# A change to a kernel

A Trainium2 kernel in raw Bass. Each change is traced through the code before it is run; then its result is given, and at the end why.

## The inputs

From the reference program:

~~~python
kernel_name = 'mk_perceiver_d1_seqx_r2_c8b27d'
~~~

The reference program's inputs, by name, type and shape:

~~~text
x: float32 [1, 512, 512]
ctx_1024: float32 [1, 8192, 512]
fside_BxSxS2_0: float32 [1, 512, 8192]
L0_xattn_Wq: float32 [512, 512]
L0_xattn_bq: float32 [512]
L0_xattn_Wk: float32 [512, 512]
L0_xattn_bk: float32 [512]
L0_xattn_Wv: float32 [512, 512]
L0_xattn_bv: float32 [512]
L0_xattn_beta_risk: float32 []
L0_xattn_beta_prio: float32 []
L0_xattn_beta_impl: float32 []
L0_attn_W_qkv: float32 [1536, 512]
L0_attn_b_qkv: float32 [1536]
L0_ffn_gate_w: float32 [8, 512]
L0_ffn_experts_gate_up: float32 [8, 1408, 512]
L0_ffn_experts_down: float32 [8, 512, 704]
L0_ffn_shared_gate_w: float32 [1408, 512]
L0_ffn_shared_up_w: float32 [1408, 512]
L0_ffn_shared_down_w: float32 [512, 1408]
L0_ffn_shared_expert_gate_w: float32 [1, 512]
~~~

## The kernel

This version passes the check below. Parts that the changes do not touch are left out, as marked.

~~~python
import itertools
from contextlib import ExitStack
import concourse.bass as bass
from concourse import mybir
F32 = mybir.dt.float32
F32R = mybir.dt.float32r
ALU = mybir.AluOpType
ACT = mybir.ActivationFunctionType
AX_X = mybir.AxisListType.X
P = 128
D = 512
S = 512
T = 8192
KC = D // P
ST = S // P
# ... lines 16 to 19 left out
SH = 11
LEAD = 8
CH = 3
WIDE = (256, 256, 192)
HALF = NI - 5 * P
MORE = 7
NU = E + MORE
RAW = 6
EPS = 1e-5
SCALE = float(D) ** -0.5
NEG = -1.0e30
HL = 3
LATE = 4 * KC
LATE_FROM = 16
EARLY = 48
KEY = 6
GROUP = 4
AHEAD = 2
WARM = 8
WARM3 = (1, 3)
R2 = 4
# ... lines 41 to 46 stand in the diff
    with ExitStack() as scope:
        KB = 1024
        base = 16512
        def at(name, shape, dt, kb):
            return nc.alloc_sbuf_tensor_at(name, shape, dt, offset=base + int(kb * KB))
        def sem(name):
            return scope.enter_context(nc.semaphore(name))
# ... lines 54 to 62 left out
        mv = at("mv", [P, ST, 2], F32, 10.25)
        std = at("std", [P, ST], F32, 10.3125)
        rstd = at("rstd", [P, ST], F32, 10.34375)
        beta = at("beta", [P, 1], F32, 10.375)
        mcol = at("mcol", [P, ST], F32, 10.40625)
        nbias = at("nbias", [P, ST], F32, 10.4375)
        rowsum = at("rowsum", [P, ST], F32, 10.46875)
        rinv = at("rinv", [P, ST], F32, 10.5)
        betas = at("betas", [P, 3], F32, 10.53125)
        lg = at("lg", [P, ST, E + 1], F32, 10.5625)
# ... lines 73 to 79 stand in the diff
        first_row = at("first_row", [P, E], F32, 11.84375)
        extra_row = at("extra_row", [P, E], F32, 11.875)
        home_s = at("home_s", [P, 1], mybir.dt.int32, 11.90625)
        gate_col = at("gate_col", [P, ST], F32, 10.90625)
        mcol_hi = at("mcol_hi", [P, ST], F32R, 10.9375)
        mcol_lo = at("mcol_lo", [P, ST], F32R, 10.96875)
        qk_hi = at("qk_hi", [P, KC, S], F32R, 12)
# ... lines 87 to 95 left out
        d_hi = [at(f"d_hi{s}", [P, 2, D], F32R, kb) for s, kb in enumerate((64, 12))]
        d_lo = [at(f"d_lo{s}", [P, 2, D], F32R, kb) for s, kb in enumerate((20, 24))]
        p32 = [at(f"p32{s}", [P, 2, S], F32, kb) for s, kb in enumerate((32, 40))]
        p_hi = [at(f"p_hi{s}", [P, 2, S], F32R, kb) for s, kb in enumerate((36, 44))]
        p_lo = [at(f"p_lo{s}", [P, 2, S], F32R, kb) for s, kb in enumerate((16, 68))]
# ... lines 101 to 146 left out
        bqkv_b = at("bqkv_b", [P, D], F32, 198)
        w_hi = [at(f"w_hi{s}", [P, 3, D], F32R, kb) for s, kb in enumerate((160, 24, 36))]
        w_lo = [at(f"w_lo{s}", [P, 3, D], F32R, kb) for s, kb in enumerate((166, 30, 42))]
        h_hi = at("h_hi", [P, 2, S], F32R, 48)
        h_lo = at("h_lo", [P, 2, S], F32R, 52)
        gated = at("gated", [P, 2, S], F32, 56)
        hid32 = at("hid32", [P, 2, S], F32, 60)
# ... lines 154 to 169 stand in the diff
        hid_e = at("hid_e", [P, CH, 2 * P], F32, 60)
        hh_e = at("hh_e", [P, CH, 2 * P], F32R, 48)
        hl_e = at("hl_e", [P, CH, 2 * P], F32R, 52)
        cmp_gt = at("cmp_gt", [P, ST, E * E], F32, 64)
        cmp_ge = at("cmp_ge", [P, ST, E * E], F32, 65)
        slot_row = at("slot_row", [P, P], F32, 68)
        chosen = at("chosen", [P, 2, ST, E], F32, 68.5)
# ... lines 177 to 181 left out
        token_col = at("token_col", [P, ST], F32, 71)
# ... lines 183 to 185 left out
        extra_from = at("extra_from", [P, E], F32, 151.3125)
        rank_of = at("rank_of", [P, CH, E], F32, 151.34375)
        hot_e = at("hot_e", [P, MORE, E], F32, 151.4375)
        which32 = at("which32", [P, MORE], F32, 151.65625)
        which = at("which", [P, MORE], mybir.dt.int32, 151.6875)
        last_expert = at("last_expert", [P, 1], mybir.dt.int32, 11.625)
        last32 = at("last32", [P, 1], F32, 11.65625)
# ... lines 193 to 201 stand in the diff
        ones16 = at("ones16", [P, P], mybir.dt.bfloat16, 204.25)
        taken16 = at("taken16", [P, ST, E], mybir.dt.bfloat16, 204.5)
# ... lines 204 to 213 stand in the diff
        def gate_bank(n):
            return (n + (n >= LEAD)) % 2
        key_loaded = sem("key_loaded")
        weights_loaded = [sem(f"weights_loaded{k}") for k in range(KC)]
        wv_loaded, wqkv_loaded, bqkv_loaded, out_stored = sem("wv_loaded"), sem("wqkv_loaded"), sem("bqkv_loaded"), sem("out_stored")
        x_loaded = [sem(f"x_loaded{st}") for st in range(ST)]
        ring1_full = [sem(f"ring1_full{s}") for s in range(U)]
        ring2_full = [sem(f"ring2_full{s}") for s in range(R2)]
        raw_full = [sem(f"raw_full{s}") for s in range(RAW)]
# ... lines 223 to 241 left out
        sum_psum, cT_even, cT_odd, o_psum = sem("sum_psum"), sem("cT_even"), sem("cT_odd"), sem("o_psum")
        sum_read = sem("sum_read")
        qkv_psum, qk2_ready, v_ready = sem("qkv_psum"), sem("qk2_ready"), sem("v_ready")
        qk2_lo_ready, v_hi_ready, v_lo_ready, pT_lo_ready = sem("qk2_lo_ready"), sem("v_hi_ready"), sem("v_lo_ready"), sem("pT_lo_ready")
        scale_ready, logitT_psum, lgT_ready = sem("scale_ready"), sem("logitT_psum"), sem("lgT_ready")
        sc_psum, nbias_ready, probs_ready, pT_psum, pT_ready, y_psum = sem("sc_psum"), sem("nbias_ready"), sem("probs_ready"), sem("pT_psum"), sem("pT_ready"), sem("y_psum")
        logit_psum, logit_ready, gexp_ready = sem("logit_psum"), sem("logit_ready"), sem("gexp_ready")
# ... lines 249 to 255 stand in the diff
        dn_last_ready = sem("dn_last_ready")
        y_ready, y_stored = sem("y_ready"), sem("y_stored")
        met_loaded = [sem(f"met_loaded{st}") for st in range(ST)]
        turned_psum, xg_hi_ready, xg_lo_ready = sem("turned_psum"), sem("xg_hi_ready"), sem("xg_lo_ready")
        home_ready = sem("home_ready")
        up_psum, silu_e_done, prod_e_done, hT_psum, hh_ready, hl_ready = sem("up_psum"), sem("silu_e_done"), sem("prod_e_done"), sem("hT_psum"), sem("hh_ready"), sem("hl_ready")
        y_psum_e, out_psum, added, met_added = sem("y_psum_e"), sem("out_psum"), sem("added"), sem("met_added")
        down_hi_ready, down_lo_ready = sem("down_hi_ready"), sem("down_lo_ready")
# ... lines 264 to 270 left out
        def _(sp):
# ... lines 272 to 288 left out
            sp.dma_start(betas[:, :], betas_in.to_broadcast([P, 3])).then_inc(key_loaded, 16)
            sp.dma_start(bv_b[:, :], bv_in.to_broadcast([P, D])).then_inc(late_small, 16)
            sp.dma_start(gate[:, :, :], gate_in).then_inc(late_small, 16)
            def load_first(s):
                sp.dma_start(ring1[:, s, :, :], stream1[s]).then_inc(ring1_full[s], 16)
            sp.dma_start(bq_b[:, :], bq_in.to_broadcast([P, D])).then_inc(bias_parts, 16)
            sp.dma_start(wk_t[:, :, :], wk_t_in).then_inc(bias_parts, 16)
            for s in range(U):
                sp.dma_start(ring1[:, s, :, :], stream1[s]).then_inc(ring1_full[s], 16)
            def refill1(first, last):
                with sp.Fori(first, last) as g:
# ... lines 300 to 312 stand in the diff
            refill1(1, 3)
            sp.wait_ge(bias_terms, KC + 1)
            sp.dma_start(key_bias_row.rearrange("o (p k) -> p (o k)", p=P), bk_wq[:, :]).then_inc(key_loaded, 16)
            refill1(3, 4)
            sp.wait_ge(key_loaded, 80)
            sp.dma_start(bk_row[:, :], key_bias_row.to_broadcast([P, D])).then_inc(key_loaded, 16)
            refill1(4, 8)
# ... lines 320 to 322 left out
            def refill2(first, last):
                with sp.Fori(first, last) as g:
# ... lines 325 to 335 left out
            for n in range(RAW):
# ... lines 337 to 340 left out
                sp.dma_start(raw_u[c][:, :, :], up_in[expert_ * 2 + c] if c < 2 else up_last_in[expert_]).then_inc(up_full[c], 16)
            def load_down(u, expert_, c, first=False):
                if not first:
                    if c < 2:
                        sp.wait_ge(dn_lo_ready, u * 2 + (c + 1 - 2))
                    else:
                        sp.wait_ge(dn_last_ready, u)
# ... lines 348 to 361 stand in the diff
            sp.wait_ge(qkv_psum, ST + 2 * KC)
            for c in range(CH):
                load_up(0, 0, c, first=True)
            for c in range(CH):
                load_down(0, 0, c, first=True)
            for n in range(RAW, SH):
                sp.wait_ge(down_lo_ready, n - RAW + 1)
                sp.dma_start(raw[:, n % RAW, :, :], shared_in[n]).then_inc(raw_full[n % RAW], 16)
# ... lines 370 to 377 stand in the diff
            extra = sp.value_load(more[0:1, 0:1], min_val=0, max_val=MORE)
            for m in range(MORE):
                with sp.If(extra > m):
                    before_ = E - 1 if m == 0 else sp.value_load(which[0:1, m - 1:m], min_val=0, max_val=E - 1)
                    load_unit(E + m, sp.value_load(which[0:1, m:m + 1], min_val=0, max_val=E - 1), before_)
            load_down(extra + (E - 1), sp.value_load(last_expert[0:1, 0:1], min_val=0, max_val=E - 1), 2)
            sp.wait_ge(y_stored, (extra + E) * 16)
# ... lines 385 to 388 left out
            for st in range(0, ST, 2):
                sp.wait_ge(added, ST + st + 1)
                sp.dma_start(out[st * P:(st + 1) * P, :], x[:, st, :]).then_inc(out_stored, 16)
            sp.wait_ge(added, ST + 5)
# ... lines 393 to 395 left out
        def _(pool):
# ... lines 397 to 413 left out
            pool.memset(blank[:, :], 0.0).then_inc(consts_ready, 1)
# ... lines 415 to 439 left out
            def low_parts(n, slot, w_slot_):
                pool.wait_ge(whi_ready, n + 1)
                pool.tensor_tensor(w_lo[w_slot_][:, 0:2, :], raw[:, slot, 0:2, :], w_hi[w_slot_][:, 0:2, :].bitcast(F32),
                                   ALU.subtract).then_inc(wlo_ready, 1)
                pool.wait_ge(down_hi_ready, n + 1)
                pool.tensor_tensor(w_lo[w_slot_][:, 2, :], raw[:, slot, 2, :], w_hi[w_slot_][:, 2, :].bitcast(F32),
                                   ALU.subtract).then_inc(down_lo_ready, 1)
            low_parts(0, 0, 0)
            pool.wait_ge(y_psum, ST)
            pool.iota(slot_row[:, :], pattern=[[1, P]], base=0, channel_multiplier=0,
# ... lines 450 to 508 stand in the diff
            act.dma_start(wq[:, 0, P:D], wq_in[:, 0, P:D]).then_inc(query_rest_loaded, 16)
            for k in range(1, 3):
                act.dma_start(wk[:, k, :], wk_in[:, k, :]).then_inc(weights_loaded[k], 16)
            def root(n, i, st):
                act.wait_ge(var_ready, (n - 1) * ST + i + 1)
                act.activation(std[:, st:st + 1], mv[:, st, 1:2], ACT.Sqrt, bias=eps[:, :]).then_inc(std_ready, 1)
            def evacuate_lnT(n, i, st, to, bank):
                cut = slice(st * P, (st + 1) * P)
                act.wait_ge(lnT_psum, (n - 1) * ST + i + 1)
                turned = ps[:, bank + st, :].rearrange("p (k c) -> p k c", k=KC)
# ... lines 519 to 522 left out
            def normal(n, i, st):
                act.wait_ge(scale_ready, (n - 1) * ST + i + 1 - (2 if n > 1 else 0) - (1 if n == 3 and i >= 2 else 0))
                to = ln_a[:, st, :] if n == 1 else ln[:, st, :] if n == 2 else rows_n[:, st, 0:D]
# ... lines 526 to 576 left out
            def probabilities(g, s):
                act.wait_ge(summed, g * R2 + (s + 1))
                act.wait_ge(shifted, g * R2 + (s + 1))
                act.activation(p32[s % 2][:, :, :], att[:, bass.ds((g * R2 + s) * 2, 2), :], ACT.Exp).then_inc(exp_done, 1)
# ... lines 581 to 587 left out
            def shift_rows(n, to, bank):
                act.wait_ge(maxb_psum, n)
                act.activation(to[:, :], ps[:, bank, :], ACT.Copy).then_inc(shift_ready, 1)
# ... lines 591 to 639 left out
            act.dma_start(bqkv_b[:, :], bqkv_in.to_broadcast([P, D])).then_inc(bqkv_loaded, 16)
# ... lines 641 to 662 left out
            def shared_sides_high(n):
                slot, w = n % RAW, n % HL
                act.wait_ge(down_done, n + (1 - HL + CREDIT))
                act.wait_ge(raw_full[slot], 16 * (n // RAW + 1))
                act.activation(w_hi[w][:, 0:2, :], raw[:, slot, 0:2, :], ACT.Copy).then_inc(whi_ready, 1)
            def shared_down_high(n):
                slot, w = n % RAW, n % HL
                act.activation(w_hi[w][:, 2, :], raw[:, slot, 2, :], ACT.Copy).then_inc(down_hi_ready, 1)
            def silu(n):
                act.wait_ge(g_psum, n + 1)
                act.wait_ge(prod_done, n + (1 - 2 + CREDIT))
                act.activation(gated[:, n % 2, :], ps[:, gate_bank(n), :], ACT.Silu).then_inc(silu_done, 1)
            def up_high(u, c):
                act.wait_ge(up_full[c], u * 16 + 16)
                act.activation(wu_hi[c][:, :, :], raw_u[c][:, :, :], ACT.Copy).then_inc(up_hi_ready, 1)
# ... lines 678 to 680 left out
            def silu_e(u, c):
                act.wait_ge(up_psum, u * CH + (c + 1))
                act.activation(gated_e[:, c, 0:WIDE[c]], ps[:, c % 2, 0:WIDE[c]], ACT.Silu).then_inc(silu_e_done, 1)
# ... lines 684 to 686 left out
            def keep(u, first=False):
# ... lines 688 to 690 left out
                act.activation(y_out[:, :], ps[:, 2, :], ACT.Copy).then_inc(y_ready, 1)
            def gathered_high(u, bank=6):
                act.wait_ge(turned_psum, u + 1)
                act.activation(xg_hi[:, :, :].rearrange("p k c -> p (k c)"), ps[:, bank, :],
                               ACT.Copy).then_inc(xg_hi_ready, 1)
            def unit(u, first=False, second=False, last=False):
                silu_e(u, 0)
                down_high(u, 1)
                if not first:
# ... lines 700 to 705 stand in the diff
                    act.wait_ge(y_psum_e, u * CH)
                down_high(u, 2)
                silu_e(u, 2)
                hidden_high(u, 1)
                if not last:
                    gathered_high(u + 1)
                    up_high(u + 1, 1)
                    hidden_high(u, 2)
                    up_high(u + 1, 2)
# ... lines 715 to 718 left out
            shared_sides_high(0)
            shared_down_high(0)
            for n, i in enumerate(DOWN):
# ... lines 722 to 726 left out
            shared_sides_high(1)
            evacuate_pT(ST - 2, DOWN[ST - 2])
            shared_down_high(1)
# ... lines 730 to 737 left out
                normal(3, n, DOWN[n])
            for n in range(2, ST):
                evacuate_lnT(3, n, DOWN[n], l_hi, 4)
            act.wait_ge(logitT_psum, 1)
            act.activation(lgT[0:2 * (E + 1), :], ps[0:2 * (E + 1), 7, :], ACT.Copy).then_inc(lgT_ready, 1)
            act.wait_ge(logit_ready, 1)
            act.activation(ex[:, :, 0:E], lg[:, :, 0:E], ACT.Exp).then_inc(gexp_ready, 1)
# ... lines 745 to 771 stand in the diff
                silu(n)
            act.wait_ge(added, ST + 2)
            act.dma_start(out[P:2 * P, :], x[:, 1, :]).then_inc(out_stored, 16)
            act.wait_ge(added, ST + 4)
            act.dma_start(out[3 * P:S, 0:D // 2], x[:, 3, 0:D // 2]).then_inc(out_stored, 16)
        @block.tensor
        def _(pe):
# ... lines 779 to 781 left out
            def turn_ln(n, i, st, src, bank):
                pe.wait_ge(ln_ready, (n - 1) * ST + i + 1)
                for k in range(KC):
                    mm = pe.transpose(ps[:, bank + st, k * P:(k + 1) * P], src[:, st, k * P:(k + 1) * P],
                                      ident[:, :])
                mm.then_inc(lnT_psum, 1)
            def product(bank, width, lhs, rhs, terms):
                for k in range(terms):
                    mm = pe.matmul(ps[:, bank, 0:width], lhs(k), rhs(k), start=(k == 0), stop=(k == terms - 1))
                return mm
            def split_product(bank, width, lhs, rhs, terms, term_ready=None):
                for k in range(terms):
# ... lines 794 to 796 left out
                    pe.matmul(ps[:, bank, 0:width], lh, rh, start=(k == 0), stop=False)
                    pe.matmul(ps[:, bank, 0:width], lh, rl, start=False, stop=False)
                    mm = pe.matmul(ps[:, bank, 0:width], ll, rh, start=False, stop=(k == terms - 1))
# ... lines 800 to 802 left out
            def keep_warm(n, bank):
                for _ in range(n):
                    pe.matmul(ps[:, bank, 0:P], ones[:, :], ones[:, :], start=True, stop=True)
# ... lines 806 to 901 left out
            def turn_maximum(tiles, bank):
                pe.wait_ge(max_done, tiles + 1)
                for q in range(ST):
                    mm = pe.transpose(ps[:, bank, q * P:(q + 1) * P], runmax[:, q * P:(q + 1) * P], ident[:, :])
# ... lines 906 to 912 left out
            def spread_late():
                pe.wait_ge(diag_ready, 2)
                pe.wait_ge(consts_ready, 5)
                for q in range(ST):
                    to = ps[:, 1, q * P:(q + 1) * P]
                    pe.matmul(to, mcol_hi[:, q:q + 1].to_broadcast([P, P]), ident_r[:, :], start=True, stop=False)
                    mm = pe.matmul(to, mcol_lo[:, q:q + 1].to_broadcast([P, P]), ident_r[:, :], start=False, stop=True)
# ... lines 920 to 1021 left out
            for n, i in enumerate(DOWN):
# ... lines 1023 to 1037 left out
            for n, i in enumerate(DOWN):
# ... lines 1039 to 1043 left out
            def side_high(n, part, bank, cols, opening):
                for k in range(KC):
                    for w in (w_hi, w_lo):
                        pe.matmul(ps[:, bank, cols], w[n][:, part, k * P:(k + 1) * P], l_hi[:, k, cols],
                                  start=(opening and k == 0 and w is w_hi), stop=False, skip_group_check=True)
            def side_begun(n, part, bank):
# ... lines 1050 to 1052 left out
                side_high(n, part, bank, first_half, True)
            def side_ended(n, part, bank, done):
                side_high(n, part, bank, second_half, False)
                for k in range(KC):
                    mm = pe.matmul(ps[:, bank, :], w_hi[n][:, part, k * P:(k + 1) * P], l_lo[:, k, :],
                                   start=False, stop=(k == KC - 1), skip_group_check=True)
                mm.then_inc(done, 1)
            turn_ln(3, 0, DOWN[0], rows_n, 4)
            keep_warm(WARM3[0], 0)
            turn_ln(3, 1, DOWN[1], rows_n, 4)
# ... lines 1063 to 1065 left out
            turn_ln(3, 2, DOWN[2], rows_n, 4)
            side_begun(1, 0, 1)
            turn_ln(3, 3, DOWN[3], rows_n, 4)
# ... lines 1069 to 1088 left out
            def side_shared(n, part, bank, done):
                split_product(bank, S, lambda k: tuple(w[n % HL][:, part, k * P:(k + 1) * P] for w in (w_hi, w_lo)),
                              lambda k: both(l_hi, l_lo, k, 0, S), KC).then_inc(done, 1)
            def up_shared(n, kept=None):
                wait_split(n)
                side_shared(n, 0, gate_bank(n), g_psum)
                if kept is not None:
                    pe.wait_ge(y_ready, kept + 1)
                side_shared(n, 1, 2 + gate_bank(n), u_psum)
            def down_shared(n):
                pe.wait_ge(h_ready, n + 1)
                pe.wait_ge(down_hi_ready, n + 1)
                pe.wait_ge(down_lo_ready, n + 1)
                for st in range(ST):
                    hi, lo = (h[:, n % 2, st * P:(st + 1) * P] for h in (h_hi, h_lo))
                    for a, b in ((hi, w_hi), (hi, w_lo), (lo, w_hi)):
                        mm = pe.matmul(ps[:, 4 + st, :], a, b[n % HL][:, 2, :],
                                       start=(n in (0, LEAD) and a is hi and b is w_hi), stop=False, skip_group_check=True)
                    if n == SH - 1:
                        mm.then_inc(out_psum, 1)
                if n < SH - 1:
                    mm.then_inc(down_done, 1)
            def up(u, c):
                pe.wait_ge(xg_lo_ready, u + 1)
                pe.wait_ge(up_lo_ready, u * CH + (c + 1))
                out_ = ps[:, c % 2, 0:2 * WIDE[c]]
                for k in range(KC):
                    pe.matmul(out_, xg_hi[:, k, :], wu_hi[c][:, k, :], start=(k == 0), stop=False)
                    pe.matmul(out_, xg_hi[:, k, :], wu_lo[c][:, k, :], start=False, stop=False)
                    mm = pe.matmul(out_, xg_lo[:, k, :], wu_hi[c][:, k, :], start=False, stop=(k == KC - 1))
# ... lines 1119 to 1125 left out
            def down(u, c):
# ... lines 1127 to 1131 left out
                for t in range(2 if c < 2 else 1):
                    hi, lo = (h[:, c, t * P:(t + 1) * P] for h in (hh_e, hl_e))
                    for i, (a, b) in enumerate(((hi, wd_hi), (hi, wd_lo), (lo, wd_hi))):
# ... lines 1135 to 1139 left out
            def turn_gathered(u, bank=6):
                pe.wait_ge(xg_full, u * 16 + 16)
                for k in range(KC):
                    mm = pe.transpose(ps[:, bank, k * P:(k + 1) * P], xgn[:, k * P:(k + 1) * P], ident[:, :])
                mm.then_inc(turned_psum, 1)
            def unit(u, first=False, last=False):
                if not first:
                    pe.wait_ge(prod_e_done, u * CH)
                up(u, 0)
# ... lines 1149 to 1157 stand in the diff
                turn_hidden(u, 1)
                if not first:
                    pe.wait_ge(y_ready, u)
                down(u, 0)
                turn_hidden(u, 2)
                down(u, 1)
            def count_places():
# ... lines 1165 to 1180 left out
            for n in range(LEAD):
                if 1 <= n < LEAD - 1:
                    up_shared(n + 1)
                if n == LEAD - 2:
                    pe.wait_ge(prod_done, LEAD - 1 + CREDIT)
                    turn_gathered(0, bank=gate_bank(n))
                down_shared(n)
            unit(0, first=True)
            pe.wait_ge(more_ready, 1)
            final = pe.value_load(more[0:1, 0:1], min_val=0, max_val=MORE) + (E - 1)
            with pe.Fori(1, final) as e:
                unit(e)
            unit(final, last=True)
            wait_split(LEAD)
            side_shared(LEAD, 0, gate_bank(LEAD), g_psum)
            down(final, 2)
            side_shared(LEAD, 1, 2 + gate_bank(LEAD), u_psum)
            for n in range(LEAD, SH):
                if n < SH - 1:
                    up_shared(n + 1, kept=final if n == LEAD else None)
                down_shared(n)
        @block.vector
        def _(dve):
# ... lines 1204 to 1208 left out
            def moments(st):
                step(dve.bn_stats(stats[:, st, :], x[:, st, :]))
                dve.bn_aggr(mv[:, st, :], stats[:, st, :]).then_inc(var_ready, 1)
# ... lines 1212 to 1215 left out
            def low_lnT(n, i, st, hi, lo, bank):
                cut = slice(st * P, (st + 1) * P)
                dve.wait_ge(lnT_ready, (n - 1) * ST + i + 1)
                turned = ps[:, bank + st, :].rearrange("p (k c) -> p k c", k=KC)
                dve.tensor_tensor(lo[:, :, cut], turned, hi[:, :, cut].bitcast(F32),
                                  ALU.subtract).then_inc(lnT_lo_ready, 1)
            def scales(n, i, st):
                dve.wait_ge(std_ready, (n - 1) * ST + i + 1)
                step(dve.reciprocal(rstd[:, st:st + 1], std[:, st:st + 1]))
                dve.tensor_scalar(nmr[:, st:st + 1], mv[:, st, 0:1], rstd[:, st:st + 1], -1.0, ALU.mult,
                                  ALU.mult).then_inc(scale_ready, 1)
            def normalize(st):
                dve.wait_ge(std_ready, st + 1)
                step(dve.reciprocal(rstd[:, st:st + 1], std[:, st:st + 1]))
                dve.tensor_scalar(ln_a[:, st, :], x[:, st, :], mv[:, st, 0:1], rstd[:, st:st + 1],
# ... lines 1231 to 1301 left out
            def shift_columns(n, bank):
                dve.wait_ge(maxT_psum, n)
                step(dve.tensor_reduce(mcol[:, :], ps[:, bank, :].rearrange("p (q c) -> p q c", q=ST), AX_X, ALU.max))
                step(dve.tensor_tensor(rowsum[:, :], mcol[:, :], nbias[:, :], ALU.add))
                step(dve.tensor_tensor(mcol[:, :], nbias[:, :], rowsum[:, :], ALU.subtract))
            def diagonal(to, of):
                return dve.tensor_tensor(to[:, :, :], ident[:, :].unsqueeze(1).to_broadcast([P, ST, P]),
                                         of.unsqueeze(2).to_broadcast([P, ST, P]), ALU.mult)
# ... lines 1310 to 1314 left out
            def shift_pair(rows, by):
                dve.tensor_tensor(rows, rows, by[:, :].unsqueeze(1).to_broadcast([P, 2, S]),
# ... lines 1317 to 1393 left out
            dve.tensor_tensor(expsum[:, :, :], expsum[:, :, :], factor[:, :].unsqueeze(1).to_broadcast([P, 2, S]),
# ... lines 1395 to 1406 left out
            with dve.Fori(2, LATE_FROM // R2) as g:
                for s in range(R2):
                    lows(g, s)
                    shift_pair(att[:, bass.ds((g * R2 + (s + AHEAD)) * 2, 2), :], shift_b)
            with dve.Fori(LATE_FROM // R2, CT // 2 // R2 - 1) as g:
                for s in range(R2):
                    lows(g, s)
                    shift_pair(att[:, bass.ds((g * R2 + (s + AHEAD)) * 2, 2), :], shift_b)
# ... lines 1415 to 1485 left out
            for n, i in enumerate(DOWN):
# ... lines 1487 to 1500 left out
            self_attended(0, DOWN[0])
            moments(DOWN[0])
            turned_low(2, DOWN[2])
            scales(3, 0, DOWN[0])
            self_attended(1, DOWN[1])
            moments(DOWN[1])
            turned_low(3, DOWN[3])
# ... lines 1508 to 1514 stand in the diff
            self_attended(3, DOWN[3])
            scales(3, 2, DOWN[2])
            moments(DOWN[3])
            scales(3, 3, DOWN[3])
            for n in range(ST):
                low_lnT(3, n, DOWN[n], l_hi, l_lo, 4)
            dve.wait_ge(logit_psum, 1)
# ... lines 1522 to 1526 left out
            step(dve.tensor_tensor(le, le, mcol[:, :].unsqueeze(2).to_broadcast([P, ST, E]), ALU.subtract))
            dve.sem_inc(logit_ready, 1)
            other = le.unsqueeze(2).to_broadcast([P, ST, E, E])
            own = le.unsqueeze(3).to_broadcast([P, ST, E, E])
# ... lines 1531 to 1534 left out
            step(dve.tensor_tensor(cmp_ge[:, :, :], cmp_ge[:, :, :],
                                   lower[:, :].unsqueeze(1).to_broadcast([P, ST, E * E]), ALU.mult))
# ... lines 1537 to 1539 left out
            def hidden(n):
                p = n % 2
                up_ = ps[:, 2 + gate_bank(n), :]
# ... lines 1543 to 1550 left out
            def token_weights():
# ... lines 1552 to 1556 left out
                step(dve.tensor_tensor(wn[:, :, 0:E], ex[:, :, 0:E], rinv[:, :].unsqueeze(2).to_broadcast([P, ST, E]),
                                       ALU.mult))
            def extra_units():
                dve.wait_ge(iota_ready, 2)
                for b in range(CH):
                    ins = dve.tensor_scalar(over[:, b, :], counts[:, ST * E:(ST + 1) * E], float((b + 1) * P), None, ALU.is_gt)
                step(ins)
                step(dve.tensor_reduce(extra_of[:, :], over[:, :, :].rearrange("p b e -> p e b"), AX_X, ALU.add))
                step(dve.tensor_reduce(most[:, :], extra_of[:, :], AX_X, ALU.add))
                earlier = cmp_gt[:, 0, :].rearrange("p (e j) -> p e j", j=E)
                low = lower[:, :].rearrange("p (e j) -> p e j", j=E)
                step(dve.tensor_tensor(earlier, low, extra_of[:, :].unsqueeze(1).to_broadcast([P, E, E]), ALU.mult))
                step(dve.tensor_reduce(extra_from[:, :], earlier, AX_X, ALU.add))
            def further_units():
                dve.tensor_copy(more[:, :], most[:, :])
                step(dve.tensor_tensor(rank_of[:, :, :], extra_from[:, :].unsqueeze(1).to_broadcast([P, CH, E]),
                                       slot_row[:, 0:CH].unsqueeze(2).to_broadcast([P, CH, E]), ALU.add))
                for m in range(MORE):
                    ins = dve.scalar_tensor_tensor(out=hot[:, m, :, :], in0=rank_of[:, :, :], scalar=float(m),
# ... lines 1576 to 1578 left out
                step(dve.tensor_tensor(which_e[:, :, :], hot_e[:, :, :],
                                       slot_row[:, 0:E].unsqueeze(1).to_broadcast([P, MORE, E]), ALU.mult))
                step(dve.tensor_reduce(which32[:, :], which_e[:, :, :], AX_X, ALU.add))
                step(dve.tensor_copy(which[:, :], which32[:, :]))
                dve.tensor_scalar(no_more[:, :], most[:, :], 0.0, float(E - 1), ALU.is_equal, ALU.mult)
                step(dve.tensor_scalar(last_m[:, :], most[:, :], 1.0, None, ALU.subtract))
# ... lines 1585 to 1588 left out
                dve.sem_inc(more_ready, 1)
            def slot_rows():
                in_unit = counts[:, 0:ST * E].rearrange("p (t e) -> p t e", e=E)
                dve.tensor_scalar(first_row[:, :], slot_row[:, 0:E], float(P), None, ALU.mult)
                dve.tensor_scalar(extra_row[:, :], extra_from[:, :], float(P), float(P * (E - 1)), ALU.mult, ALU.add)
                step(dve.tensor_scalar(in_extra[:, :, :], in_unit, float(P), None, ALU.is_ge))
                step(dve.tensor_tensor(extra_row[:, :], extra_row[:, :], first_row[:, :], ALU.subtract))
                dve.tensor_tensor(row_by[:, :, :], in_unit, first_row[:, :].unsqueeze(1).to_broadcast([P, ST, E]), ALU.add)
                step(dve.tensor_tensor(in_extra[:, :, :], in_extra[:, :, :],
                                       extra_row[:, :].unsqueeze(1).to_broadcast([P, ST, E]), ALU.mult))
                step(dve.tensor_tensor(row_by[:, :, :], row_by[:, :, :], in_extra[:, :, :], ALU.add))
                for c in range(2):
                    dve.scalar_tensor_tensor(out=carried[:, c, :, :], in0=rank[:, :, :], scalar=float(c),
                                             in1=wn[:, :, :], op0=ALU.is_equal, op1=ALU.mult)
                    ins = dve.scalar_tensor_tensor(out=chosen[:, c, :, :], in0=rank[:, :, :], scalar=float(c),
                                                   in1=row_by[:, :, :], op0=ALU.is_equal, op1=ALU.mult)
                step(ins)
# ... lines 1606 to 1614 stand in the diff
                                  ALU.subtract).then_inc(up_lo_ready, 1)
            def up_low_half(u, c, second):
                k = slice(KC // 2, KC) if second else slice(0, KC // 2)
                if not second:
                    dve.wait_ge(up_hi_ready, u * CH + (c + 1))
                ins = dve.tensor_tensor(wu_lo[c][:, k, :], raw_u[c][:, k, :], wu_hi[c][:, k, :].bitcast(F32), ALU.subtract)
                if second:
# ... lines 1622 to 1626 left out
            def gathered_low(u, bank=6):
                dve.wait_ge(xg_hi_ready, u + 1)
                dve.tensor_tensor(xg_lo[:, :, :].rearrange("p k c -> p (k c)"), ps[:, bank, :],
                                  xg_hi[:, :, :].bitcast(F32).rearrange("p k c -> p (k c)"),
                                  ALU.subtract).then_inc(xg_lo_ready, 1)
            def product_e(u, c):
                dve.wait_ge(silu_e_done, u * CH + (c + 1))
                w = WIDE[c]
# ... lines 1635 to 1648 left out
            def add_met(st):
                dve.wait_ge(met_loaded[st], 32)
                for c in range(2):
                    if c:
                        dve.wait_ge(met_added, 2 * st + 1)
                    dve.scalar_tensor_tensor(out=x[:, st, :], in0=met[:, c, st, :], scalar=weight_of[:, c, st:st + 1],
                                             in1=x[:, st, :], op0=ALU.mult, op1=ALU.add).then_inc(met_added, 1)
            def add_shared(st, part=slice(0, D)):
                dve.scalar_tensor_tensor(out=x[:, st, part], in0=ps[:, 4 + st, part], scalar=gate_col[:, st:st + 1],
                                         in1=x[:, st, part], op0=ALU.mult, op1=ALU.add).then_inc(added, 1)
# ... lines 1659 to 1665 stand in the diff
                if not last:
                    up_low_half(u + 1, 0, False)
                product_e(u, 1)
                hidden_low(u, 0)
                if not last:
                    up_low_half(u + 1, 0, True)
                product_e(u, 2)
                hidden_low(u, 1)
                if not last:
# ... lines 1675 to 1678 left out
                    up_low(u + 1, 2)
# ... lines 1680 to 1682 left out
            for n in range(LEAD):
                hidden(n)
                if n == 0:
                    dve.wait_ge(place_psum, 1)
                    step(dve.tensor_copy(counts[:, :], ps[:, 5, 0:(ST + 1) * E]))
                    dve.sem_inc(counts_read, 1)
                    token_weights()
                if n == 1:
                    extra_units()
                if n == 2:
# ... lines 1693 to 1704 stand in the diff
            final = dve.value_load(more[0:1, 0:1], min_val=0, max_val=MORE) + (E - 1)
            with dve.Fori(1, final) as e:
                unit(e)
            unit(final, last=True)
            hidden(LEAD)
            hidden(LEAD + 1)
            for st in range(ST):
                add_met(st)
            hidden(SH - 1)
# ... lines 1714 to 1718 left out
def kernel(x, ctx_1024, fside_BxSxS2_0, L0_xattn_Wq, L0_xattn_bq, L0_xattn_Wk, L0_xattn_bk, L0_xattn_Wv, L0_xattn_bv,
# ... lines 1720 to 1743 left out
    up = np.stack([sides(0, WIDE[0]), sides(WIDE[0], WIDE[1])], axis=1)
    down = np.concatenate([dn, dn[:, 5 * P:]], axis=1).reshape(E, CH, 2, P, D).transpose(0, 1, 3, 2, 4)
    b_qkv = np.asarray(L0_attn_b_qkv)
    given = {
# ... lines 1748 to 1761 left out
        "up_in": up.reshape(2 * E, P, KC, 2 * WIDE[0]),
        "up_last_in": sides(2 * WIDE[0], WIDE[2]),
# ... lines 1764 to 1772 left out
    args = {name: nc.dram_tensor(name, a.shape, mybir.dt.from_np(a.dtype), kind="ExternalInput").ap()
            for name, a in given.items()}
    result = nc.dram_tensor("result", (S, D), F32, kind="ExternalOutput").ap()
# ... lines 1776 to 1778 left out
~~~

## The check

Each version is built for the chip and then run in the instruction-level simulator with its race detector on. The run must end, and the outputs must be finite and agree with the reference within bounds. A version can fail by a data race, a semaphore race, a deadlock, NaN or inf, wrong values, a read of memory that it has not written, or a refusal by the build. The simulator fills memory that was never written with NaN and refuses most reads of bytes that still belong to an earlier tile. The race detector takes semaphore waits and drains, with what follows from them, as order. Queue order serves between TensorE's matmuls and transposes, except in the row-tile case below; on another engine it does not order a compute instruction's write after an earlier compute instruction's read, whatever the distance. It also counts as data races, when nothing orders them, two engines on one PSUM bank and 32-partition quadrant, reads included; two matmuls from different row tiles of one tiling mode into one bank and quadrant; and two Pool instructions in which different Q7 cores both read or both write the same 16 partitions, the cores being counted from each operand's start partition. A wait on an engine's compute instruction covers its earlier compute instructions. Most reads of SBUF or PSUM bytes last written under another tensor's name are refused, padding included.

## Change 1, to the kernel above

~~~diff
--- before.py
+++ after.py
@@ -41,6 +41,7 @@
 DOWN = tuple(reversed(range(ST)))
 SB = 4
 CREDIT = 3
+ROW = D + 16
 def perceiver_layer(nc, x_in, stream1, ctx_in, wq_in, wk_in, wq_t_in, wk_t_in, bq_in, bk_in, wv_in, wqkv_in, gate_in, shared_in, up_in,
                     up_last_in, down_in,
                     cols_in, bv_in, bqkv_in, betas_in, out):
@@ -73,7 +74,7 @@
         ex = at("ex", [P, ST, E + 1], F32, 10.75)
         wn = at("wn", [P, ST, E], F32, 11)
         rank = at("rank", [P, ST, E], F32, 11.25)
-        info_all = at("info_all", [P, NU, 2], F32, 11.5)
+        home_all = at("home_all", [P, NU], F32, 11.5)
         row32 = at("row32", [P, 2, ST], F32, 11.75)
         row_of = at("row_of", [P, 2, ST], mybir.dt.int32, 11.78125)
         weight_of = at("weight_of", [P, 2, ST], F32, 11.8125)
@@ -154,16 +155,16 @@
         raw = at("raw", [P, RAW, 3, D], F32, 72)
         raw_u = [at(f"raw_u{c}", [P, KC, 2 * WIDE[c]], F32, kb) for c, kb in enumerate((108, 116, 124))]
         raw_d = [at(f"raw_d{c}", [P, 2, D], F32, kb) for c, kb in enumerate((130, 134, 138))]
-        wu_hi = [at(f"wu_hi{c}", [P, KC, 2 * WIDE[c]], F32R, kb) for c, kb in enumerate((142, 72, 90))]
-        wu_lo = [at(f"wu_lo{c}", [P, KC, 2 * WIDE[c]], F32R, kb) for c, kb in enumerate((198, 80, 102))]
+        wu_hi = [at(f"wu_hi{c}", [P, KC, 2 * WIDE[c]], F32R, kb) for c, kb in enumerate((142, 64, 102))]
+        wu_lo = [at(f"wu_lo{c}", [P, KC, 2 * WIDE[c]], F32R, kb) for c, kb in enumerate((198, 72, 84))]
         wd_hi = [at(f"wd_hi{c}", [P, 2, D], F32R, kb) for c, kb in enumerate((152, 156, 16))]
         wd_lo = [at(f"wd_lo{c}", [P, 2, D], F32R, kb) for c, kb in enumerate((176, 12, 20))]
-        rows_n = at("rows_n", [P, ST, D], F32, 152)
-        xgn = at("xgn", [P, D], F32, 174)
-        y_out = at("y_out", [P, D], F32, 172)
+        rows_n = at("rows_n", [P, ST, ROW], F32, 151.75)
+        xgn = at("xgn", [P, D + 1], F32, 172)
+        y_out = at("y_out", [P, D], F32, 82)
         met = at("met", [P, 2, ST, D], F32, 108)
         xg_hi = at("xg_hi", [P, KC, P], F32R, 180)
-        xg_lo = at("xg_lo", [P, KC, P], F32R, 88)
+        xg_lo = at("xg_lo", [P, KC, P], F32R, 80)
         l_hi = at("l_hi", [P, KC, S], F32R, 182)
         l_lo = at("l_lo", [P, KC, S], F32R, 190)
         gated_e = at("gated_e", [P, CH, 2 * P], F32, 56)
@@ -193,9 +194,8 @@
         last_m = at("last_m", [P, 1], F32, 11.6875)
         no_more = at("no_more", [P, 1], F32, 11.71875)
         last_hot = at("last_hot", [P, MORE], F32, 69.46875)
-        pairs = at("pairs", [P, ST, 2, 2], F32, 151.84375)
-        most = at("most", [P, 1], F32, 151.75)
-        more = at("more", [P, 1], mybir.dt.int32, 151.78125)
+        most = at("most", [P, 1], F32, 11.5625)
+        more = at("more", [P, 1], mybir.dt.int32, 11.59375)
         gate_parts = at("gate_parts", [P, KC, 2 * (E + 1)], F32R, 200)
         lgT = at("lgT", [P, S], F32, 202)
         before = at("before", [P, P], mybir.dt.bfloat16, 204)
@@ -204,10 +204,9 @@
         nmr = at("nmr", [P, ST], F32, 204.75)
         blank = at("blank", [P, D // 2], F32, 206)
         ones_r = at("ones_r", [P, P], F32R, 207)
-        slots = nc.dram_tensor("slots", (NU * P + 1, D), F32, kind="Internal").ap()
+        slots = nc.dram_tensor("slots", (NU * P, ROW), F32, kind="Internal").ap()
         home = nc.dram_tensor("home", (2 * S + 1, D), F32, kind="Internal").ap()
         key_bias_row = nc.dram_tensor("key_bias_row", (1, D), F32, kind="Internal").ap()
-        slot_info = nc.dram_tensor("slot_info", (NU * P, 2), F32, kind="Internal").ap()
         ps = scope.enter_context(nc.psum_tensor("ps", [P, 8, 512], F32))
         def turned_hidden(c):
             return ps[:, 3 + c, 0:2 * P]
@@ -249,7 +248,7 @@
         taken_ready, place_psum, counts_read = sem("taken_ready"), sem("place_psum"), sem("counts_read")
         iota_ready, more_ready = sem("iota_ready"), sem("more_ready")
         cleared, rows_ready, xg_full = sem("cleared"), sem("rows_ready"), sem("xg_full")
-        rows_out, info_out, info_full = sem("rows_out"), sem("info_out"), sem("info_full")
+        rows_out, second_homes, home_kept = sem("rows_out"), sem("second_homes"), sem("home_kept")
         up_full = [sem(f"up_full{c}") for c in range(CH)]
         dn_full = [sem(f"dn_full{c}") for c in range(CH)]
         up_hi_ready, up_lo_ready, dn_hi_ready, dn_lo_ready = sem("up_hi_ready"), sem("up_lo_ready"), sem("dn_hi_ready"), sem("dn_lo_ready")
@@ -300,13 +299,10 @@
                     for s in range(U):
                         sp.wait_ge(att_ready, g * U + (s - U + 1 + SB))
                         sp.dma_start(ring1[:, s, :, :], stream1[g * U + s]).then_inc(ring1_full[s], 16)
-                    sp.dma_start(slots[bass.ds(g * P - P, P), :].rearrange("p (h c) -> p h c", h=2),
-                                 blank[:, :].unsqueeze(1).to_broadcast([P, 2, D // 2])).then_inc(cleared, 16)
+                    sp.dma_start(slots[bass.ds(g * P - P, P), :].rearrange("p (h c) -> p h c", h=3),
+                                 blank[:, 0:ROW // 3].unsqueeze(1).to_broadcast([P, 3, ROW // 3])).then_inc(cleared, 16)
             assert NU == CT // U - 1
             sp.wait_ge(consts_ready, 3)
-            sp.dma_start(slot_info.rearrange("(p r) c -> p (r c)", p=P), blank[:, 0:2 * NU]).then_inc(cleared, 16)
-            sp.dma_start(slots[NU * P:NU * P + 1, :].rearrange("p (h c) -> p h c", h=2),
-                         blank[0:1, :].unsqueeze(1).to_broadcast([1, 2, D // 2])).then_inc(cleared, 16)
             sp.wait_ge(key_loaded, 32)
             sp.dma_start(wq_t[:, :, :], wq_t_in).then_inc(key_loaded, 16)
             sp.dma_start(bk_b[:, :], bk_in.to_broadcast([P, D])).then_inc(key_loaded, 16)
@@ -348,14 +344,18 @@
                 sp.dma_start(raw_d[c][:, :, :], down_in[expert_ * CH + c]).then_inc(dn_full[c], 16)
             def load_rows(u, first=False):
                 if not first:
+                    sp.wait_ge(home_kept, u)
                     sp.wait_ge(turned_psum, u)
-                sp.dma_start(xgn[:, :], slots[bass.ds(u * P, P), :]).then_inc(xg_full, 16)
+                sp.dma_start(xgn[:, :], slots[bass.ds(u * P, P), 0:D + 1]).then_inc(xg_full, 16)
             def load_unit(u, expert_, expert_before, second=False):
-                load_rows(u)
+                if not second:
+                    load_rows(u)
                 load_up(u, expert_, 0)
                 if not second:
                     load_down(u - 1, expert_before, 2)
                 load_up(u, expert_, 1)
+                if second:
+                    load_rows(u)
                 load_up(u, expert_, 2)
                 load_down(u, expert_, 0)
                 load_down(u, expert_, 1)
@@ -370,8 +370,6 @@
             sp.wait_ge(rows_out, 16 * 2 * ST)
             load_rows(0, first=True)
             load_unit(1, 1, 0, second=True)
-            sp.wait_ge(info_out, 16 * 2 * ST)
-            sp.dma_start(info_all[:, :, :], slot_info.rearrange("(u p) c -> p u c", p=P)).then_inc(info_full, 16)
             with sp.Fori(2, E) as e:
                 load_unit(e, e, e - 1)
             sp.wait_ge(more_ready, 1)
@@ -450,59 +448,61 @@
                       allow_small_or_imprecise_dtypes=True).then_inc(iota_ready, 1)
             pool.iota(token_col[:, :], pattern=[[P, ST]], base=1, channel_multiplier=1,
                       allow_small_or_imprecise_dtypes=True).then_inc(iota_ready, 1)
-            def scatter_rows(first, last):
-                for c, st in itertools.islice(itertools.product(range(2), range(ST)), first, last):
+            def scatter_rows(c, first, last):
+                for st in range(first, last):
                     pool.indirect_dma_start(slots, bass.IndirectOffsetOnAxis(row_of[:, c, st:st + 1], 0),
                                             rows_n[:, st, :], None).then_inc(rows_out, 16)
-            def scatter_info(first, last):
-                for c, st in itertools.islice(itertools.product(range(2), range(ST)), first, last):
-                    pool.indirect_dma_start(slot_info, bass.IndirectOffsetOnAxis(row_of[:, c, st:st + 1], 0),
-                                            pairs[:, st, c, :], None).then_inc(info_out, 16)
             def down_last_low(u, last=False):
                 pool.wait_ge(dn_hi_ready, u * CH + CH)
                 if not last:
                     pool.wait_ge(up_lo_ready, u * CH + (CH + 1))
                 pool.tensor_tensor(wd_lo[2][:, :, :], raw_d[2][:, :, :], wd_hi[2][:, :, :].bitcast(F32),
                                    ALU.subtract).then_inc(dn_last_ready, 1)
-            for n in range(1, LEAD + 2):
+            for n in range(1, LEAD + 1):
                 if n == 2:
                     pool.wait_ge(h_ready, 1)
                 low_parts(n, n % RAW, n % HL)
                 if n == 4:
-                    pool.wait_ge(cleared, 16 * (NU + 2))
+                    pool.wait_ge(cleared, 16 * NU)
                     pool.wait_ge(rows_ready, 1)
-                    scatter_rows(0, 3)
+                    scatter_rows(0, 0, 3)
                 if n == 5:
-                    scatter_rows(3, 6)
+                    scatter_rows(0, 3, ST)
                 if n == 6:
-                    scatter_rows(6, 8)
-                if n == 8:
-                    scatter_info(0, 3)
-                if n == 9:
-                    scatter_info(3, 6)
-            down_last_low(0)
-            scatter_info(6, 8)
-            low_parts(SH - 1, (SH - 1) % RAW, (SH - 1) % HL)
+                    pool.wait_ge(rows_out, 16 * ST)
+                    pool.tensor_scalar(rows_n[:, :, D], rows_n[:, :, D], float(S), None, ALU.add).then_inc(second_homes, 1)
+                    pool.wait_ge(second_homes, 1)
+                    scatter_rows(1, 0, ST)
+            def keep_home(u):
+                pool.wait_ge(xg_full, u * 16 + 16)
+                pool.tensor_copy(home_all[:, bass.ds(u, 1)], xgn[:, D:D + 1]).then_inc(home_kept, 1)
             def send_home(u, first=False):
                 if not first:
                     pool.wait_ge(y_stored, u * 16)
-                pool.tensor_copy(home_s[:, :], info_all[:, bass.ds(u, 1), 0]).then_inc(home_ready, 1)
+                pool.wait_ge(home_kept, u + 1)
+                pool.tensor_copy(home_s[:, :], home_all[:, bass.ds(u, 1)]).then_inc(home_ready, 1)
                 pool.wait_ge(y_ready, u + 1)
                 pool.wait_ge(home_ready, u + 1)
                 pool.tensor_tensor(blank[:, 0:1], blank[:, 0:1], blank[:, 1:2], ALU.add)
                 pool.indirect_dma_start(home, bass.IndirectOffsetOnAxis(home_s[:, :], 0),
                                         y_out[:, :], None).then_inc(y_stored, 16)
+            keep_home(0)
+            keep_home(1)
+            down_last_low(0)
             pool.wait_ge(more_ready, 1)
             final = pool.value_load(more[0:1, 0:1], min_val=0, max_val=MORE) + (E - 1)
-            pool.wait_ge(info_full, 16)
             send_home(0, first=True)
+            keep_home(2)
             down_last_low(1)
             with pool.Fori(2, final) as e:
                 send_home(e - 1)
+                keep_home(e + 1)
                 down_last_low(e)
             send_home(final - 1)
             down_last_low(final, last=True)
+            low_parts(LEAD + 1, (LEAD + 1) % RAW, (LEAD + 1) % HL)
             send_home(final)
+            low_parts(SH - 1, (SH - 1) % RAW, (SH - 1) % HL)
         @block.scalar
         def _(act):
             act.dma_start(wk[:, 0, key_half[1]], wk_in[:, 0, key_half[1]]).then_inc(weights_loaded[0], 16)
@@ -700,6 +700,9 @@
                     keep(u - 1, first=second)
                 if not last:
                     up_high(u + 1, 0)
+                else:
+                    shared_sides_high(LEAD + 1)
+                    shared_down_high(LEAD + 1)
                 silu_e(u, 1)
                 hidden_high(u, 0)
                 if not first:
@@ -745,27 +748,28 @@
             act.activation(ex[:, :, E], lg[:, :, E], ACT.Exp, scale=-1.0).then_inc(gexp_ready, 1)
             for n in range(LEAD):
                 silu(n)
-                shared_sides_high(n + 2)
-                shared_down_high(n + 2)
+                if n + 2 <= LEAD:
+                    shared_sides_high(n + 2)
+                    shared_down_high(n + 2)
+                if n == LEAD - 4:
+                    up_high(0, 0)
+                if n == LEAD - 3:
+                    act.wait_ge(more_ready, 1)
+                    up_high(0, 1)
                 if n == LEAD - 2:
-                    up_high(0, 0)
-                if n == LEAD - 1:
-                    act.wait_ge(down_lo_ready, 8)
-                    up_high(0, 1)
-            gathered_high(0, bank=gate_bank(LEAD - 2))
-            act.wait_ge(down_lo_ready, 10)
-            up_high(0, 2)
+                    act.wait_ge(down_lo_ready, RAW)
+                    up_high(0, 2)
             act.wait_ge(rows_out, 16 * 2 * ST)
             down_high(0, 0)
+            gathered_high(0, bank=gate_bank(LEAD - 2))
             unit(0, first=True)
-            shared_sides_high(SH - 1)
-            shared_down_high(SH - 1)
-            act.wait_ge(more_ready, 1)
             unit(1, second=True)
             final = act.value_load(more[0:1, 0:1], min_val=0, max_val=MORE) + (E - 1)
             with act.Fori(2, final) as e:
                 unit(e)
             unit(final, last=True)
+            shared_sides_high(SH - 1)
+            shared_down_high(SH - 1)
             silu(LEAD)
             keep(final)
             for n in range(LEAD + 1, SH):
@@ -1149,9 +1153,11 @@
                 if not first:
                     down(u - 1, 2)
                 if first:
-                    pe.wait_ge(added, ST)
+                    pe.wait_ge(added, 1)
                 if not last:
                     turn_gathered(u + 1)
+                if first:
+                    pe.wait_ge(added, ST)
                 up(u, 1)
                 turn_hidden(u, 0)
                 up(u, 2)
@@ -1508,7 +1514,7 @@
             dve.wait_ge(std_ready, 2 * ST + 2)
             step(dve.reciprocal(rstd[:, DOWN[1]:DOWN[1] + 1], std[:, DOWN[1]:DOWN[1] + 1]))
             dve.wait_ge(ln_ready, 2 * ST + 1)
-            dve.tensor_scalar(rows_n[:, DOWN[1], :], x[:, DOWN[1], :], mv[:, DOWN[1], 0:1],
+            dve.tensor_scalar(rows_n[:, DOWN[1], 0:D], x[:, DOWN[1], :], mv[:, DOWN[1], 0:1],
                               rstd[:, DOWN[1]:DOWN[1] + 1], ALU.subtract, ALU.mult).then_inc(ln_ready, 1)
             self_attended(2, DOWN[2])
             moments(DOWN[2])
@@ -1606,9 +1612,8 @@
                 dve.tensor_reduce(weight_of[:, :, :], carried[:, :, :, :], AX_X, ALU.add)
                 step(dve.tensor_reduce(row32[:, :, :], chosen[:, :, :, :], AX_X, ALU.add))
                 step(dve.tensor_copy(row_of[:, :, :], row32[:, :, :]))
-                for c in range(2):
-                    dve.tensor_scalar(pairs[:, :, c, 0], token_col[:, :], float(c * S), None, ALU.add)
-                dve.tensor_copy(pairs[:, :, :, 1], weight_of[:, :, :].rearrange("p c t -> p t c")).then_inc(rows_ready, 1)
+                dve.tensor_copy(rows_n[:, :, D:ROW],
+                                token_col[:, :].unsqueeze(2).to_broadcast([P, ST, ROW - D])).then_inc(rows_ready, 1)
             def up_low(u, c):
                 dve.wait_ge(up_hi_ready, u * CH + (c + 1))
                 dve.tensor_tensor(wu_lo[c][:, :, :], raw_u[c][:, :, :], wu_hi[c][:, :, :].bitcast(F32),
@@ -1659,7 +1664,7 @@
             def unit(u, first=False, last=False):
                 if first:
                     dve.wait_ge(down_done, LEAD + CREDIT)
-                    for st in range(ST):
+                    for st in (2, 0, 1, 3):
                         add_shared(st)
                 product_e(u, 0)
                 down_low(u, 1)
@@ -1693,12 +1698,13 @@
                     slot_rows()
                 if n == 3:
                     further_units()
+                if n == LEAD - 3:
+                    up_low(0, 0)
                 if n == LEAD - 2:
-                    up_low(0, 0)
-                if n == LEAD - 1:
-                    dve.wait_ge(down_lo_ready, 9)
+                    dve.wait_ge(down_lo_ready, 8)
                     up_low(0, 1)
             gathered_low(0, bank=gate_bank(LEAD - 2))
+            dve.wait_ge(down_lo_ready, LEAD + 1)
             up_low(0, 2)
             down_low(0, 0)
             unit(0, first=True)
~~~

### Trace

1. Hunks in order.
 - `ROW = D + 16` is 528.
 - `info_all` becomes `home_all` [P, NU] at 11.5.
 - `wu_hi[1]`, `wu_hi[2]`, `wu_lo[1]`, `wu_lo[2]`, `rows_n`, `xgn`, `y_out` and `xg_lo` move; `rows_n` and `xgn` grow.
 - `pairs` goes; `most` and `more` move to 11.5625 and 11.59375.
 - `slots` becomes (NU*P, ROW); `slot_info` goes.
 - Semaphores `info_out`, `info_full` become `second_homes`, `home_kept`.
 - SP: clears in thirds, two clears removed, `load_rows` gated on `home_kept`, later for unit 1, info load removed.
 - Pool: scatters regrouped, `keep_home` added, shared weights 9 and 10 split late.
 - ACT: `up_high(0, *)` earlier, weights 9 and 10 late.
 - PE: `added` wait split around `turn_gathered`.
 - DVE: token column written into `rows_n`, add order (2, 0, 1, 3), `up_low(0, *)` earlier.

2. Layout, in KiB. `rows_n` is 4*528*4 = 8448 B, so 151.75 to 160, meeting `w_hi0` at 160. Below it `which` ends at 151.6875 + 28 B, about 151.715. `home_all` with NU = 15 (E = 8) is 60 B and ends at 11.5586, below `most`; `more` ends before `last_expert` at 11.625. `xgn` is 2052 B from 172, below `wd_lo0` at 176. The others are `wu_hi1` 64–72, `wu_lo1` 72–80, `xg_lo` 80–82, `y_out` 82–84, `wu_lo2` 84–90 and `wu_hi2` 102–108. No two buffers live together overlap here. Who owned 151.75–152 before `rows_n` lies in omitted lines.

3. Do the moved buffers trample `raw`? Slots are 6 KiB from 72: slot 0 72–78, 1 78–84, 2 84–90, 3 90–96, 4 96–102, 5 102–108. The last use of slots 0, 1, 2 and 5 is by n = 6, 7, 8 and 5; n = 9 and 10 sit in slots 3 and 4, untouched by unit buffers. `wu_hi2` follows `act.wait_ge(down_lo_ready, RAW)`, so low parts 0..5 are done. `wu_lo1` and later `xg_lo` follow `dve.wait_ge(down_lo_ready, 8)`. `wu_lo2` follows `LEAD + 1` = 9. ACT's own earlier reads are covered because Pool waited `down_hi_ready` before each increment. `y_out` follows PE's use of `xg_lo`, itself behind the wait for 8. Each overlap has a matching count.

4. `wu_hi1` at 64–72 lands on `cmp_gt`, `slot_row`, `chosen`, `token_col` and `last_hot`. ACT waits `more_ready` before `up_high(0, 1)`. DVE raises it at the end of `further_units`, n = 3, after `slot_rows` at n = 2, whose last read of `token_col` precedes it. Pool's later scatters read `row_of` at 11.78 and `rows_n`, outside this range. No printed later read remains.

5. `up_low(0, 0)` now runs at n = 5 and writes 198–206, over `lgT`, `before` and `taken16`. DVE has waited `logit_psum` and `place_psum` by n = 0, so PE's reads are finished; `blank` starts at 206. Closed.

6. Clearing. 3*176 = 528, within the 256 columns of `blank`. `refill1` clears g = 1 to 15, as the assert `NU == CT // U - 1` implies: 15 DMAs, and Pool waits `16 * NU`. The dropped trailing slot row is not needed by either chosen expert, since extra units end at E + MORE - 1. Empty rows give home 0, while `token_col` starts at 1; the largest home is 512 + 512 = 1024, inside 2*S + 1 rows.

7. Is column D updated while the first scatter reads it? Four DMAs are issued for c = 0, then `pool.wait_ge(rows_out, 16 * ST)` = 64 with just those four issued, so each must be complete. The Trainium skill's DMA page says a full increment means the data landed. Then the add of S, a wait on `second_homes`, and four more scatters reach 128, the value SP and ACT wait for. The scatter reads all 528 columns: 0:D from the norms, D:ROW from the DVE copy carrying `rows_ready`. Every byte has a writer under `rows_n`, and PE's transposes read only columns below D.

8. `xgn` now has two readers. `load_rows(u)` waits `home_kept >= u` and `turned_psum >= u`, so both are finished with unit u-1. `keep_home` runs for 0, 1, 2, then e + 1 for e = 2..final-1, that is 3..final: all units once. `send_home(u)` waits `home_kept, u + 1` before reading, which covers Pool reading its own write.

9. Can Pool's wait in `keep_home` close a cycle? At the start, `keep_home(1)` needs `load_rows(1)`, which needs `home_kept` 1, `turned_psum` 1 (PE, n = 6) and the two earlier `load_up` calls. Their waits are partly omitted; their buffers are freed by `up_low(0, 0)` and `up_low(0, 1)`, which need low parts only to 7, already issued by Pool. In a middle trip e = 4, `keep_home(5)` needs SP past `load_unit(4)`: `load_down(3, 2)` wants `dn_last_ready` 3, from `down_last_low(2)`, issued. `turned_psum` 5 comes from PE unit 3, and `send_home(3)` already required PE in unit 4. The last, `keep_home(final)`, has the same shape. No cycle appears.

10. Lead loop. ACT at n = 6 issues weights 8, needing downs 0..5, then waits for low part 5. PE at n = 6 needs low part 7, from weights 7 at ACT n = 5, needing downs 0..4. Pool's scatter at n = 4 needs `rows_ready` from DVE n = 2. All of these lie earlier on the other queues.

11. Late weights. Weights 9 need `down_done` 10 and weights 10 need 11; CREDIT 3 plus eight lead downs gives 11. Pool splits 9 after `down_last_low(final, last=True)` and before `send_home(final)`. PE needs `down(final, 2)` first, then split 9 for `up_shared(9)`; `keep(final)` comes after `silu(LEAD)`, whose split 8 was done in the lead loop. Split 10 follows. The end drains.

12. PSUM: `turn_gathered(1)` writes bank 6 after `added` 1. The first add is st = 2, bank 4 + 2 = 6, so the reordered tuple frees exactly that bank; the remaining adds read banks 4, 5 and 7. `turn_hidden` uses banks 3 to 5 and still follows `added, ST`. Reading 1 as any add would have been a bank collision; this order fits.

13. Operands: Pool touches only SBUF, and strided `rows_n[:, :, D]` steps along the free dimension. Register slices of `home_all` resemble the former `info_all` ones and are [P, 1] on both sides.

14. The riskiest new access is the rewrite of `rows_n[:, :, D]` between two scatters, closed by `pool.wait_ge(rows_out, 16 * ST)`. The residual doubt is the unseen earlier owner of the 256 bytes below 152 and the shifted row boundaries. No printed line gives a fault, so the forecast is a pass.

Verdict before the run: it passes the check (chance of passing: 80 in 100).

### Result

The version passed the check. It also gave the right result on a Trainium2 chip.

## Why change 1 passed

A near version read memory that it had not written, or went out of bounds:

~~~text
RuntimeError: Attempt to read data for sbuf tensor rows_n_177 (id: 134) accessed memory that's potentially conflicting with
  - late_l_131 (line 52, 
~~~

From that version to this one:

~~~diff
--- before.py
+++ after.py
@@ -1613,5 +1613,6 @@
                 step(dve.tensor_reduce(row32[:, :, :], chosen[:, :, :, :], AX_X, ALU.add))
                 step(dve.tensor_copy(row_of[:, :, :], row32[:, :, :]))
-                dve.tensor_copy(rows_n[:, :, D], token_col[:, :]).then_inc(rows_ready, 1)
+                dve.tensor_copy(rows_n[:, :, D:ROW],
+                                token_col[:, :].unsqueeze(2).to_broadcast([P, ST, ROW - D])).then_inc(rows_ready, 1)
             def up_low(u, c):
                 dve.wait_ge(up_hi_ready, u * CH + (c + 1))
~~~

The easiest place to break was the widened row. `rows_n` became `[P, ST, ROW]` with `ROW = D + 16`, so each row has 16 columns past D, while the norms write only `0:D`. The scatter sends `rows_n[:, st, :]`, all 528 columns. So every column from D to ROW must be written under the name `rows_n` first.

The passing lines do that: `dve.tensor_copy(rows_n[:, :, D:ROW], token_col[:, :].unsqueeze(2).to_broadcast([P, ST, ROW - D])).then_inc(rows_ready, 1)`. Pool waits `rows_ready` before the first scatter, so all 2112 bytes of each row then belong to `rows_n`.

The near version wrote only `rows_n[:, :, D]`, leaving 15 columns, 60 bytes per row, unwritten. Its message says a read of `rows_n` met bytes "potentially conflicting with" `late_l`, an earlier tensor at that place. The message does not print the reading instruction; the scatter is the likely one, since the other printed reads of `rows_n` stop at D or take column D alone. The rule comes from the check: most reads of bytes last written under another tensor's name are refused, padding included.

The update of column D between the two scatter groups is held by `pool.wait_ge(rows_out, 16 * ST)`.

The trace in hindsight. Step 7 decided it: it noted that the scatter reads all 528 columns, 0:D from the norms and D:ROW from the DVE copy behind `rows_ready`. That is the point on which the near version failed.

Step 6 is true: "Empty rows give home 0" holds because the clears zero whole rows of `ROW`; the count of 15 clears and the maximum home of 1024 recount correctly.

No false number was found. Step 1 is wrong in one item: "`up_low(0, *)` earlier" holds for `up_low(0, 0)` and `up_low(0, 1)` only, since `up_low(0, 2)` still follows `gathered_low(0, bank=gate_bank(LEAD - 2))` and gains a wait. Steps 2 and 9 rested on left-out lines: the earlier owners of the moved bytes, and the waits inside `load_up`. Step 14's doubt about the 256 bytes below 152 and the row ends is settled for the simulator by the pass; the chip result was also right.

To carry over. When a tile's row is widened and a DMA sends the whole row, check that every added column, padding included, is written under that tile's name before the DMA reads it.
